# A change to a kernel

A Trainium2 kernel in raw Bass for eight cores. Each change is traced through the code before it is run; then its result is given, and at the end why.

## The inputs

From the reference program:

~~~python
kernel_name = 'mk_sandwich_d1_jaxref_1024_8fa582'
~~~

The reference program's inputs, by name, type and shape, before any split over the cores:

~~~text
L0_attn_x: float32 [8, 4096, 1024]
L0_ffn_slot_init: float32 [64, 1024]
L0_ffn_w1: float32 [2048, 512]
L0_ffn_b1: float32 [512]
L0_ffn_w2: float32 [512, 64]
L0_ffn_b2: float32 [64]
L0_ffn_tau: float32 [1]
L0_ffn_Wih: float32 [3072, 1024]
L0_ffn_Whh: float32 [3072, 1024]
L0_ffn_bih: float32 [3072]
L0_ffn_bhh: float32 [3072]
L0_ffn_wq: float32 [1024, 256]
L0_ffn_bq: float32 [256]
L0_ffn_wk: float32 [1024, 256]
L0_ffn_bk: float32 [256]
L0_ffn_wv: float32 [1024, 1024]
L0_ffn_bv: float32 [1024]
L0_ffn_ln_g: float32 [1024]
L0_ffn_ln_b: float32 [1024]
L0_ffn_wvp: float32 [1024, 1024]
L0_ffn_bvp: float32 [1024]
L0_ffn_wo: float32 [1024, 1024]
L0_ffn_bo: float32 [1024]
~~~

## The kernel

This version passes the check below. Parts that the changes do not touch are left out, as marked.

~~~python
import numpy as np
import ml_dtypes
import concourse.bass as bass
import concourse.mybir as mybir
from concourse.bass_utils import run_bass_kernel_spmd
from contextlib import ExitStack
F32 = mybir.dt.float32
BF16 = mybir.dt.bfloat16
AF = mybir.ActivationFunctionType
OP = mybir.AluOpType
AX = mybir.AxisListType.X
P = 128
NT = 32
NP = NT // 2
D = 1024
H = 512
NS = 64
DQ = 256
EPS = 1e-5
ROOT_EPS = EPS ** 0.5
NCORES = 8
NX1 = 5
NPAIRED = 12
NX3 = 8
GC = 4
NW = 3
NSP = 4
NMID = 3
NCHUNK = 52
NG = NCHUNK // GC
ROWS = ("bhr", "bhz", "bhn", "bir", "biz", "bin", "bv", "bvp", "g", "b", "bo")
NROW = 2 * len(ROWS)
SELECT = {"r": ("bhr", "bir"), "z": ("bhz", "biz"), "hn": ("bhn",), "in": ("bin",), "bv": ("bv",),
          "bvp": ("bvp",), "g": ("g",), "b": ("b",), "bo0": 0, "bo1": 1}
NSEL = len(SELECT)
def _build():
    nc = bass.Bass("TRN2", target_bir_lowering=False, dynamic_dma_scratch_size=4096)
    def din(name, shp, dt=F32):
        return nc.dram_tensor(name, shp, dt, kind="ExternalInput").ap()
    x_d = din("x", [NT * P, D])
    out_d = nc.dram_tensor("out", [NT * P, D], F32, kind="ExternalOutput").ap()
    w1a_d = din("w1a", [GC, P, D])
    w1b_d = din("w1b", [GC, P, D])
    w2_d = din("w2", [P, 4 * NS])
    b1_d = din("b1", [H])
    b2_d = din("b2", [NS])
    tau_d = din("tau", [1])
    st_d = din("slotT", [P, 8 * NS])
    spk_d = din("slotP", [P, H])
    whh_d = din("whh", [3, 2, GC, P, D])
    wmid_d = din("wmid", [NG, GC, P, D])
    x2_d = nc.dram_tensor("x2", [2 * NSP * P, D], F32, kind="Internal").ap()
    rows_d = din("rows", [NROW, H])
    bqk_d = din("bqk", [P, 4])
    cmat_d = din("c_mat", [P, 4 * P], BF16)
    ce2_d = din("c_e2", [P, NT])
    cps_d = din("c_ps", [P, P])
    csel_d = din("c_sel", [NS, NSEL * P], BF16)
    x_r = x_d.rearrange("(j p) c -> p j c", p=P)
    out_r = out_d.rearrange("(j p) c -> p j c", p=P)
    x2_r = x2_d.rearrange("(j p) c -> p j c", p=P)
    def row(ap, n, parts):
        return ap.rearrange("(o j) -> o j", o=1).broadcast_to((parts, n))
    es = ExitStack()
    with es:
        sbt = lambda name, shp, dt=F32: es.enter_context(nc.sbuf_tensor(name, shp, dt))
        sem = lambda name: es.enter_context(nc.semaphore(name))
# ... lines 68 to 81 left out
        r3 = vr
        half = sbt("half", [P, 4])
        nb = sbt("nb", [P, NT])
        tmp = sbt("tmp", [P, 8])
        smT = sbt("smT", [P, 8], BF16)
        smf = sbt("smf", [P, 8])
        crow = sbt("crow", [P, H], BF16)
        brow = sbt("brow", [NS, H], BF16)
        csel = sbt("csel", [NS, NSEL * P], BF16)
        tau = sbt("tau_s", [P, 1])
        itau = sbt("itau", [P, 1])
        dnr = mv[:, 0:1]
        bn6 = sbt("bn6", [P, 24])
        bqk = sbt("bqk_s", [P, 4])
        wsl = sbt("wsl", [P, NW * GC * D], BF16)
        x1b = sbt("x1b", [P, NX1 * D], BF16)
        tri, upr, one, eye = (cmat[:, k * P:(k + 1) * P] for k in range(4))
        R0 = es.enter_context(nc.psum_tensor("R0", [P, D], F32))
        R1 = es.enter_context(nc.psum_tensor("R1", [P, D], F32))
        R2 = es.enter_context(nc.psum_tensor("R2", [P, D], F32))
        R3 = es.enter_context(nc.psum_tensor("R3", [P, D], F32))
        RR = [R0, R1, R2, R3]
        SI = R2[:, 0:H]
        XB = R2[:, H:D].bitcast(BF16)
        BA = R3[:, 0:H]
        BB = R3[:, H:D]
        SPARE = R0[:, H:D]
        DN = R1[:, 0:1]
        ea = ExitStack()
        sba = lambda name, shp, dt=F32: ea.enter_context(nc.sbuf_tensor(name, shp, dt))
# ... lines 112 to 117 left out
        eb = db
# ... lines 119 to 128 left out
        sbm = lambda name, shp, dt=F32: em.enter_context(nc.sbuf_tensor(name, shp, dt))
        msl = sbm("msl", [P, NMID * GC * D], BF16)
        spk = x1b[:, 4 * D:5 * D].bitcast(F32)
        c_ps = sbm("cps", [P, P])
        aT = sbm("aT", [P, NP * P], BF16)
        siT = sbm("siT", [P, H], BF16)
        svd = sbm("svd", [P, D], BF16)
        snb = svd[:, 0:H]
        snT = svd[:, H:D]
        vb = siT
        svT = x1b[:, 4 * D:5 * D]
        svf = wsl[:, 8 * D:10 * D].bitcast(F32)
# ... lines 141 to 144 left out
        sm = sbm("smx", [P, 16])
        st3 = sbm("st3", [P, 4])
        em.close()
        pr = gh[:, 0:H]
        pz = gh[:, H:D]
        hn = gh[:, D:D + H]
        yv = pr
        def xs(j):
            return sb_x[:, j * D:(j + 1) * D]
        def x1s(j):
            return x1b[:, (j % NX1) * D:(j % NX1 + 1) * D]
        def x3s(j):
            return x3b[:, (j % NX3) * D:(j % NX3 + 1) * D]
        def pair(p):
            return sb_x[:, 2 * p * D:2 * (p + 1) * D]
        def slot(g):
            if NW <= g < NW + NSP:
                return pair(g - NW).bitcast(BF16)
            ten, k = ((wsl, g) if g < NW else (x1b, 0) if g == 7 else (msl, g - 8) if g < 11 else (wsl, g - 11))
            return ten[:, k * GC * D:(k + 1) * GC * D]
        def wch(c):
            return slot(c // GC)[:, (c % GC) * D:(c % GC + 1) * D]
        xTv = xT[:].rearrange("p (u c t k) -> p u c t k", u=2, t=2, k=P)
        s_xin = {a: sem(f"xin{a}") for a in (0, 1, *range(2, NT, 2))}
        s_wm = [sem(f"wm{g}") for g in range(NG)]
# ... lines 170 to 173 left out
        (s_st, s_w1a, s_w1b, s_w2, s_cmat, s_e2, s_tau, s_b1, s_b2, s_sel, s_bqk, s_spk, s_ps, s_out) = (
            sem(f"d_{n}") for n in ("st", "w1a", "w1b", "w2", "cmat", "e2", "tau", "b1", "b2", "sel", "bqk",
                                    "spk", "ps", "out"))
        s_set, s_r1, s_s2, s_r3, s_x3 = (sem(n) for n in ("set", "r1", "s2", "r3", "x3"))
        s_x1 = [sem("x1even"), sem("x1odd")]
        s_bn, s_agg, s_var, s_x2, s_xT = (sem(n) for n in ("bn", "agg", "var", "x2", "xT"))
        s_log, s_top, s_low, s_dist, s_wgt, s_al = (sem(n) for n in ("log", "top", "low", "dist", "wgt", "al"))
        s_smT, s_bhi, s_brow, s_itau, s_csum, s_crow = (
            sem(n) for n in ("smT", "bhi", "brow", "itau", "csum", "crow"))
        s_cum, s_tr, s_hA, s_hB, s_lg, s_si, s_gate, s_c0 = (
            sem(n) for n in ("cum", "tr", "hA", "hB", "lg", "si", "gate", "c0"))
        s_sqc, s_sqx, s_gA, s_gB, s_exp, s_gh = (
            sem(n) for n in ("sqc", "sqx", "gA", "gB", "exp", "gh"))
        (s_dn, s_siT0, s_pr, s_pz, s_pn, s_alT, s_snT0, s_qk, s_sc, s_pv, s_ebT0, s_sco, s_gb, s_psm, s_yT0, s_pvp, s_svT0,
         s_po) = (sem("m_" + n) for n in ("dn", "siT0", "pr", "pz", "pn", "alT", "snT0", "qk", "sc", "pv", "ebT0", "sco",
                                          "gb", "psm", "yT0", "pvp", "svT0", "po"))
        (s_siT, s_ebd0, s_gates, s_snT, s_qk1, s_soft, s_norm, s_yT, s_svT, s_mean, s_svd0) = (
            sem("m_" + n) for n in ("siT", "ebd0", "gates", "snT", "qk1", "soft", "norm", "yT", "svT", "mean", "svd0"))
        (s_tr_r, s_tr_z, s_tr_n, s_aT, s_eb, s_vb, s_svb, s_svT1, s_svf, s_svd1, s_yrs) = (
            sem("m_" + n) for n in ("tanh_r", "tanh_z", "tanh_n", "aT", "eb", "vb", "svb", "svT1", "svf", "svd1",
                                    "yrs"))
        s_tp, s_tq, s_tv, s_ts, s_tf = (sem("t_" + n) for n in ("prod", "sqr", "var", "scale", "sum"))
        def group(j):
            return j // 2 if j < NPAIRED else NPAIRED // 2 + (j - NPAIRED) // 4
        def group_size(j):
            return (2 if j % 2 else 0) if j < NPAIRED else (4 if j % 4 == 3 else 0)
        def xin(j):
            return s_xin[j if j < 2 else j - j % 2]
        FIRST, LAST = -4, NP + 6
        SPILL_AT = {4: 0, 5: 1, 6: 2, 7: 3}
        LOAD_AT = {8: (2,), 10: (0, 1), 11: (3,), 12: (4,), 13: (5,), 14: (6,)}
        GATE_AT = {5: 0, 7: 1, 9: 2}
        turns = list(range(2 * NSP, NT)) + list(range(2 * NSP))
        def by4(ap):
            return ap.rearrange("p (t s) -> p t s", s=NS)
        def sp_program(s):
            def load_x(a, n):
                s.dma_start(out=sb_x[:, a * D:(a + n) * D].rearrange("p (j c) -> p j c", c=D),
                            in_=x_r[:, a:a + n, :]).then_inc(s_xin[a], 16)
# ... lines 213 to 222 left out
            for i in range(FIRST, LAST):
                if i == NP:
                    s.dma_start(out=bqk[:], in_=bqk_d).then_inc(s_bqk, 16)
                    s.wait_ge(s_cum, NT)
                    s.dma_start(out=spk, in_=spk_d).then_inc(s_spk, 16)
# ... lines 228 to 239 left out
            s.wait_ge(s_sqx, NT)
            s.dma_start(out=c_ps[:], in_=cps_d).then_inc(s_ps, 16)
            for p in range(NSP):
                s.wait_ge(s_spill[p], 16)
                if p == 0:
                    s.wait_ge(s_pz, 2)
                elif p < 3:
                    s.wait_ge(s_pn, p)
                else:
                    s.wait_ge(s_qk, 1)
                s.wait_ge(s_wm[12], 16)
                s.dma_start(out=pair(p).rearrange("p (j c) -> p j c", c=D),
                            in_=x2_r[:, 2 * p:2 * p + 2, :]).then_inc(s_back[p], 16)
# ... lines 253 to 256 left out
        def pool_program(g):
            def load(name_sem, out, in_):
                g.dma_start(out=out, in_=in_).then_inc(name_sem, 16)
            def load_group(name_sem, out, in_):
                load(name_sem, out.rearrange("p (k c) -> p k c", c=D), in_.rearrange("k p c -> p k c"))
            def load_whh(n):
                for u in range(2):
                    load_group(s_whh[n][u], whh_at[n][:, u * GC * D:(u + 1) * GC * D], whh_d[n, u])
            def stats_pow(j):
                n = group_size(j)
                if n:
                    a = j - n + 1
                    g.wait_ge(s_var, group(j) + 1)
                    g.tensor_tensor(r1[:, a:j + 1], r1[:, a:j + 1], half[:, 0:n], op=OP.pow).then_inc(s_r1, 1)
            def make_x1(j):
                if not 0 <= j < NT:
                    return
                if j % (2 if j < NPAIRED else 4) == 0:
                    g.wait_ge(s_r1, group(j) + 1)
                if j >= NX1:
                    g.wait_ge(s_cum, j - NX1 + 3)
                g.tensor_scalar(x1s(j), xs(j), nm[:, j:j + 1], r1[:, j:j + 1],
                                op0=OP.add, op1=OP.mult).then_inc(s_x1[j % 2], 1)
            def scale2(j):
                if not 0 <= j < NT:
                    return
                g.wait_ge(s_sqc, j + 1)
                g.tensor_tensor(s2[:, j:j + 1], s2[:, j:j + 1], half[:, 0:1], op=OP.pow).then_inc(s_s2, 1)
            def make_x3(j):
# ... lines 286 to 296 left out
                g.tensor_scalar(x3s(j), xs(j), nm[:, j:j + 1], r3[:, j:j + 1],
                                op0=OP.add, op1=OP.mult).then_inc(s_x3, 1)
            load(s_st, sT[:], st_d)
            g.memset(rowf, 0.0).then_inc(s_set, 1)
# ... lines 301 to 309 left out
            for i in range(FIRST, LAST):
# ... lines 311 to 333 left out
                if i > 4 and 2 * i + 7 < NT:
                    stats_pow(2 * i + 7)
                if i <= 4 and 2 * i + 4 >= 0:
                    stats_pow(2 * i + 5 if i < 4 else 2 * i + 7)
                make_x1(2 * i + 4)
            g.wait_ge(s_hA, NP)
            load_group(s_wm[8], slot(8), wmid_d[8])
            g.wait_ge(s_lg, NP)
            load_group(s_wm[9], slot(9), wmid_d[9])
            g.wait_ge(s_si, NT)
            load_group(s_wm[10], slot(10), wmid_d[10])
            for n in (11, 12):
                g.wait_ge(s_pr, n - 10)
                load_group(s_wm[n], slot(n), wmid_d[n])
            g.wait_ge(s_norm, 8)
            g.tensor_tensor(sm[:, 10:11], sm[:, 9:10], half[:, 0:1], op=OP.pow).then_inc(s_yrs, 1)
            for u, j in enumerate(turns):
                g.wait_ge(s_tq, u + 1)
                g.tensor_scalar(s2[:, j:j + 1], sq[:, j:j + 1], EPS, 1.0, op0=OP.add, op1=OP.mult).then_inc(s_tv, 1)
                g.wait_ge(s_tv, u + 1)
                g.tensor_tensor(s2[:, j:j + 1], s2[:, j:j + 1], half[:, 0:1], op=OP.pow).then_inc(s_ts, 1)
        def dve_program(v):
            def stats(j):
                b = bn6[:, (j % 2) * 12:(j % 2) * 12 + 12]
# ... lines 358 to 363 left out
                if n:
# ... lines 365 to 368 left out
                    v.tensor_scalar(nb[:, a:j + 1], mvp[:, :, 0], -1.0 / 32.0, ROOT_EPS / 32.0,
                                    op0=OP.mult, op1=OP.add)
                    v.tensor_scalar(r1[:, a:j + 1], mvp[:, :, 1], EPS, None, op0=OP.add).then_inc(s_var, 1)
            def make_x2(j):
                if not 0 <= j < NT:
                    return
                v.wait_ge(s_s2, j + 1)
                v.scalar_tensor_tensor(xs(j), RR[j % 2][:], s2[:, j:j + 1], xs(j),
                                       op0=OP.mult, op1=OP.add).then_inc(s_x2, 1)
            def evac_t(j):
                if not 0 <= j < NT:
                    return
                v.wait_ge(s_tr, j + 1)
                v.tensor_copy(xTv[:, j // 2 % 2, :, j % 2, :],
                              XB.rearrange("p (c k) -> p c k", k=P)).then_inc(s_xT, 1)
            def top(i):
                if not 0 <= i < NP:
# ... lines 386 to 396 left out
                for t2 in range(2):
                    v.wait_ge(s_top, 2 * i + t2 + 1)
                    v.tensor_scalar(db[:, o + t2 * NS:o + (t2 + 1) * NS], lg[:, t2 * NS:(t2 + 1) * NS],
                                    m8[:, 8 * t2 + 7:8 * t2 + 8], -1e30, op0=OP.is_lt, op1=OP.mult).then_inc(s_low, 1)
                for t2 in range(2):
                    v.wait_ge(s_low, 2 * i + t2 + 1)
# ... lines 403 to 405 left out
            def weigh(i):
                if not (0 <= i < NP and i % 2):
                    return
                k = i // 2
                v.wait_ge(s_exp, k + 1)
                v.tensor_reduce(zb[:], by4(eb[:]), axis=AX, op=OP.add).then_inc(s_wgt, 1)
                v.wait_ge(s_wgt, 2 * k + 1)
                v.reciprocal(rz[:], zb[:]).then_inc(s_wgt, 1)
                v.wait_ge(s_wgt, 2 * k + 2)
                v.tensor_tensor(by4(alpha[:, 4 * k * NS:4 * (k + 1) * NS]), by4(eb[:]),
                                rz[:].unsqueeze(2).broadcast_to((P, 4, NS)), op=OP.mult).then_inc(s_al, 1)
            def slot_mean():
                v.wait_ge(s_st, 16)
                v.tensor_reduce(smf[:], by4(sT[:]), axis=AX, op=OP.add).then_inc(s_smT, 1)
                v.wait_ge(s_smT, 1)
                v.tensor_scalar(smT[:], smf[:], 1.0 / NS, None, op0=OP.mult).then_inc(s_smT, 1)
            def bias_rows():
                v.wait_ge(s_set, 4)
                v.wait_ge(s_rows[0], 16)
                v.wait_ge(s_rows[1], 16)
                v.tensor_copy(brow[0:32, :], rowf[0:32, :]).then_inc(s_brow, 1)
                v.tensor_copy(htb[32:64, H:D], rowf[32:64, :]).then_inc(s_bhi, 1)
                v.wait_ge(s_bhi, 1)
                v.tensor_tensor(brow[32:64, :], rowf[32:64, :], htb[32:64, H:D],
                                op=OP.subtract).then_inc(s_brow, 1)
            def tau_row():
                v.wait_ge(s_tau, 16)
                v.tensor_reduce(tmp[:, 0:1], tau[:], axis=AX, op=OP.max,
                                apply_absolute_value=True).then_inc(s_itau, 1)
                v.wait_ge(s_itau, 1)
                v.tensor_scalar(tmp[:, 1:2], tmp[:, 0:1], 0.1, None, op0=OP.add).then_inc(s_itau, 1)
                v.wait_ge(s_itau, 2)
                v.reciprocal(itau[:], tmp[:, 1:2]).then_inc(s_itau, 1)
            def const_row():
                v.wait_ge(s_c0, 1)
                v.wait_ge(s_b1, 16)
                v.tensor_tensor(b1r, SI[0:NS, :], b1r, op=OP.add).then_inc(s_csum, 1)
                v.wait_ge(s_csum, 1)
                v.tensor_copy(crow[0:1, :], b1r[0:1, :]).then_inc(s_crow, 1)
                v.tensor_copy(htb[32:33, 0:H], b1r[32:33, :]).then_inc(s_csum, 1)
                v.wait_ge(s_csum, 2)
                v.tensor_tensor(crow[32:33, :], b1r[32:33, :], htb[32:33, 0:H],
                                op=OP.subtract).then_inc(s_crow, 1)
            for i in range(FIRST, LAST):
# ... lines 450 to 474 left out
                make_x2(2 * i + 1)
            v.wait_ge(s_dn, 2)
            v.tensor_scalar(dnr, DN, 1e-8, None, op0=OP.add).then_inc(s_siT, 1)
            v.wait_ge(s_siT, 1)
            v.reciprocal(dnr, dnr).then_inc(s_siT, 1)
            v.wait_ge(s_siT, 2)
            v.wait_ge(s_si, NT)
            v.wait_ge(s_sqx, NT)
            v.tensor_scalar(snb, SI, dnr, None, op0=OP.mult).then_inc(s_siT, 1)
            def turned(dst, dup=1):
                xv = XB[:, 0:4 * P].rearrange("p (k h s) -> p k h s", h=2, s=NS)
                return dst.rearrange("p (h k u s) -> p k h u s", h=2, k=4, u=dup)[:, :, :, 0, :], xv
            v.memset(ebd[:], 0.0).then_inc(s_ebd0, 1)
            v.wait_ge(s_siT0, 1)
            v.tensor_copy(*turned(siT[:])).then_inc(s_siT, 1)
            v.wait_ge(s_pr, 2)
            v.wait_ge(s_gh, 3)
            v.tensor_tensor(pr, BA, pr, op=OP.add).then_inc(s_gates, 1)
            v.wait_ge(s_tr_r, 1)
            v.scalar_tensor_tensor(hn, pr, 1.0, hn, op0=OP.add, op1=OP.mult).then_inc(s_gates, 1)
            v.wait_ge(s_pz, 2)
            v.tensor_tensor(pz, BB, pz, op=OP.add).then_inc(s_gates, 1)
            v.wait_ge(s_pn, 2)
            v.wait_ge(s_gates, 2)
            v.scalar_tensor_tensor(hn, hn, 0.5, R0[:, 0:H], op0=OP.mult, op1=OP.add).then_inc(s_gates, 1)
            v.wait_ge(s_tr_z, 1)
            v.tensor_scalar(pr, pz, -0.5, 0.5, op0=OP.mult, op1=OP.add).then_inc(s_gates, 1)
            v.wait_ge(s_spk, 16)
            v.scalar_tensor_tensor(spk, pz, 1.0, spk, op0=OP.add, op1=OP.mult).then_inc(s_gates, 1)
            v.wait_ge(s_tr_n, 1)
            v.wait_ge(s_gates, 5)
            v.tensor_tensor(hn, hn, pr, op=OP.mult).then_inc(s_gates, 1)
            v.wait_ge(s_gates, 7)
            v.scalar_tensor_tensor(snb, spk, 0.5, hn, op0=OP.mult, op1=OP.add).then_inc(s_gates, 1)
            v.wait_ge(s_gates, 8)
            v.scalar_tensor_tensor(hn, spk, 0.5, hn, op0=OP.mult, op1=OP.add).then_inc(s_gates, 1)
            v.wait_ge(s_snT0, 1)
            v.tensor_copy(*turned(snT)).then_inc(s_snT, 1)
            v.wait_ge(s_qk, 1)
            v.wait_ge(s_bqk, 16)
            for k in range(2):
                v.tensor_scalar(qd[:, k * P:(k + 1) * P].rearrange("p (u s) -> p u s", s=NS),
                                R0[:, k * NS:(k + 1) * NS].unsqueeze(1).broadcast_to((P, 2, NS)), bqk[:, k:k + 1],
                                1.0 / 16.0, op0=OP.add, op1=OP.mult).then_inc(s_qk1, 1)
                v.tensor_scalar(kTs[:, k * NS:(k + 1) * NS], R0[:, (2 + k) * NS:(3 + k) * NS], bqk[:, 2 + k:3 + k],
                                None, op0=OP.add).then_inc(s_qk1, 1)
            v.wait_ge(s_sc, 1)
            v.tensor_reduce(sm[:, 0:1], R1[:, H:H + NS], axis=AX, op=OP.max).then_inc(s_soft, 1)
            v.wait_ge(s_soft, 1)
            v.tensor_scalar(sm[:, 1:2], sm[:, 0:1], -1.0, None, op0=OP.mult).then_inc(s_soft, 1)
            v.wait_ge(s_eb, 2)
            v.reciprocal(sm[:, 3:4], sm[:, 2:3]).then_inc(s_soft, 1)
            v.wait_ge(s_ebT0, 1)
            v.tensor_copy(ebT[:], XB[:, 0:P]).then_inc(s_soft, 1)
            v.wait_ge(s_sco, 1)
            v.wait_ge(s_soft, 3)
            v.wait_ge(s_gates, 9)
            v.scalar_tensor_tensor(yv, BB, sm[:, 3:4], hn, op0=OP.mult, op1=OP.add).then_inc(s_norm, 1)
            v.wait_ge(s_norm, 1)
            v.bn_stats(bn6[:, 0:6], yv).then_inc(s_norm, 1)
            v.wait_ge(s_norm, 2)
            v.bn_aggr(st3[:, 0:2], bn6[:, 0:6]).then_inc(s_norm, 1)
            v.wait_ge(s_norm, 3)
            v.tensor_tensor(st3[:, 2:3], st3[:, 0:1], st3[:, 0:1], op=OP.mult).then_inc(s_norm, 1)
            v.wait_ge(s_psm, 1)
            v.tensor_copy(sm[:, 4:7], R1[:, H:H + 3]).then_inc(s_norm, 1)
            v.wait_ge(s_norm, 5)
            v.tensor_scalar(sm[:, 7:8], sm[:, 4:5], -1.0, None, op0=OP.mult).then_inc(s_norm, 1)
            v.wait_ge(s_norm, 6)
            v.scalar_tensor_tensor(sm[:, 8:9], sm[:, 4:5], sm[:, 7:8], sm[:, 6:7],
                                   op0=OP.mult, op1=OP.add).then_inc(s_norm, 1)
            v.wait_ge(s_norm, 7)
            v.scalar_tensor_tensor(sm[:, 9:10], sm[:, 5:6], EPS, sm[:, 8:9],
                                   op0=OP.add, op1=OP.add).then_inc(s_norm, 1)
            v.wait_ge(s_gb, 2)
            v.scalar_tensor_tensor(yv, yv, sm[:, 7:8], SI, op0=OP.add, op1=OP.mult).then_inc(s_norm, 1)
            v.wait_ge(s_norm, 9)
            v.wait_ge(s_yrs, 1)
            v.scalar_tensor_tensor(snb, yv, sm[:, 10:11], R1[:, 0:H], op0=OP.mult, op1=OP.add).then_inc(s_norm, 1)
            v.wait_ge(s_yT0, 1)
            v.tensor_copy(*turned(siT[:])).then_inc(s_yT, 1)
            v.wait_ge(s_svT0, 1)
            v.tensor_copy(*turned(svT, 2)).then_inc(s_svT, 1)
            v.wait_ge(s_svf, 2)
            v.tensor_scalar(sm[:, 13:14], sm[:, 11:12], sm[:, 12:13], -1.0 / D,
                            op0=OP.add, op1=OP.mult).then_inc(s_mean, 1)
            v.wait_ge(s_mean, 1)
            v.tensor_scalar(svd[:, 0:H], svf[:, 0:H], sm[:, 13:14], None, op0=OP.add).then_inc(s_svd0, 1)
            for u, j in enumerate(turns):
                v.wait_ge(s_ts, u + 1)
                if j < 2 * NSP and j % 2 == 0:
                    v.wait_ge(s_back[j // 2], 16)
                v.scalar_tensor_tensor(xs(j), RR[u % 4][:], s2[:, j:j + 1], xs(j),
                                       op0=OP.mult, op1=OP.add).then_inc(s_tf, 1)
        def act_program(a):
            def load(name_sem, out, in_):
                a.dma_start(out=out, in_=in_).then_inc(name_sem, 16)
            def sq_c(j):
                if not 0 <= j < NT:
                    return
                if j == 0:
                    a.wait_ge(s_e2, 16)
                else:
                    a.wait_ge(s_sqc, j)
                a.wait_ge(s_cum, j + 1)
                a.activation(junk[:, 0:D], RR[j % 2][:], AF.Square, scale=1.0 / 32.0, bias=c_e2[:, j:j + 1],
                             accum_out=sq[:, j:j + 1]).then_inc(s_sqc, 1)
            def sq_x(j):
                if not 0 <= j < NT:
                    return
                a.wait_ge(s_x2, j + 1)
                if j:
                    a.wait_ge(s_sqx, j)
                a.activation(junk[:, D:2 * D], xs(j), AF.Square, scale=1.0 / 32.0, bias=nb[:, j:j + 1],
                             accum_out=vr[:, j:j + 1]).then_inc(s_sqx, 1)
            def gelu_a(i):
                if 0 <= i < NP:
                    a.wait_ge(s_hA, i + 1)
                    a.activation(htb[:, 0:H], BA, AF.Gelu).then_inc(s_gA, 1)
            def gelu_b(i):
                if 0 <= i < NP:
                    a.wait_ge(s_hB, i + 1)
                    a.activation(htb[:, H:D], BB, AF.Gelu).then_inc(s_gB, 1)
            def exps(i):
                if not (0 <= i < NP and i % 2):
                    return
                k = i // 2
                a.preload_act_table(AF.Exp)
                if k == 0:
                    a.wait_ge(s_itau, 3)
                a.wait_ge(s_dist, 4 * k + 4)
                a.activation(eb[:], db[:], AF.Exp, scale=itau[:]).then_inc(s_exp, 1)
                if k < NT // 4 - 1:
                    a.preload_act_table(AF.Gelu)
# ... lines 609 to 620 left out
            for i in range(FIRST, LAST):
                sq_c(2 * i)
                gelu_b(i - 3)
                if i in GATE_AT:
                    n = GATE_AT[i]
                    a.wait_ge(s_gate, n + 1)
                    a.activation(gh[:, n * H:(n + 1) * H], BB, AF.Identity).then_inc(s_gh, 1)
                gelu_a(i - 3)
                sq_x(2 * i - 1)
# ... lines 630 to 634 left out
            a.wait_ge(s_gates, 1)
            a.activation(pr, pr, AF.Tanh, scale=0.5).then_inc(s_tr_r, 1)
            a.wait_ge(s_gates, 3)
            a.activation(pz, pz, AF.Tanh, scale=0.5).then_inc(s_tr_z, 1)
            a.wait_ge(s_gates, 4)
            a.activation(hn, hn, AF.Tanh).then_inc(s_tr_n, 1)
            def keep_alpha_t(q):
                a.wait_ge(s_alT, q + 1)
                a.activation(aT[:, 4 * q * P:4 * (q + 1) * P], SPARE.bitcast(BF16)[:, 0:4 * P],
                             AF.Identity).then_inc(s_aT, 1)
            keep_alpha_t(0)
            keep_alpha_t(1)
            keep_alpha_t(2)
            a.wait_ge(s_soft, 2)
            for h in range(2):
                a.activation(ebd[h * NS:(h + 1) * NS, h * NS:(h + 1) * NS], R1[h * NS:(h + 1) * NS, H:H + NS], AF.Exp,
                             bias=sm[h * NS:(h + 1) * NS, 1:2],
                             accum_out=sm[h * NS:(h + 1) * NS, 2:3]).then_inc(s_eb, 1)
            keep_alpha_t(3)
            a.wait_ge(s_pv, 2)
            a.activation(vb[:], BA, AF.Identity).then_inc(s_vb, 1)
            a.wait_ge(s_pvp, 2)
            a.activation(vb[:], BA, AF.Identity).then_inc(s_svb, 1)
            a.wait_ge(s_svT, 1)
            a.activation(svT.rearrange("p (h k u s) -> p k h u s", h=2, k=4, u=2)[:, :, :, 1, :],
                         XB[:, 0:4 * P].rearrange("p (k h s) -> p k h s", h=2, s=NS), AF.Identity).then_inc(s_svT1, 1)
            for h in range(2):
                a.wait_ge(s_po, h + 1)
                a.activation(svf[:, h * H:(h + 1) * H], R0[:, h * H:(h + 1) * H], AF.Identity,
                             accum_out=sm[:, 11 + h:12 + h]).then_inc(s_svf, 1)
            a.wait_ge(s_mean, 1)
            a.activation(svd[:, H:D], svf[:, H:D], AF.Identity, bias=sm[:, 13:14]).then_inc(s_svd1, 1)
            for u, j in enumerate(turns):
                a.wait_ge(s_tp, u + 1)
                if u:
                    a.wait_ge(s_tq, u)
                a.activation(svT, RR[u % 4][:], AF.Square, scale=1.0 / 32.0,
                             accum_out=sq[:, j:j + 1]).then_inc(s_tq, 1)
        def pe_program(e):
            def cumsum(j):
                if not 0 <= j < NT:
                    return
                R = RR[j % 2]
                if j >= 2:
                    e.wait_ge(s_x2, j - 1)
                    for h in range(2):
                        e.matmul(R[:, h * H:(h + 1) * H], upr, x1s(j - 2)[:, h * H:(h + 1) * H],
                                 start=False, stop=False, skip_group_check=True)
                if j >= 1:
                    for h in range(2):
                        e.matmul(R[:, h * H:(h + 1) * H], one, x1s(j - 1)[:, h * H:(h + 1) * H],
                                 start=(j == 1), stop=False, skip_group_check=True)
                else:
                    e.wait_ge(s_cmat, 16)
                e.wait_ge(s_x1[j % 2], j // 2 + 1)
                e.matmul(R[:, 0:H], tri, x1s(j)[:, 0:H], start=(j == 0), stop=True, skip_group_check=True)
                e.matmul(R[:, H:D], tri, x1s(j)[:, H:D], start=(j == 0), stop=True,
                         skip_group_check=True).then_inc(s_cum, 1)
            def trans(j):
                if not 0 <= j < NT:
                    return
                e.wait_ge(s_x3, j + 1)
                if j % 2:
                    e.wait_ge(s_xT, j)
                for dc in range(8):
                    t = e.transpose(XB[:, dc * P:(dc + 1) * P], x3s(j)[:, dc * P:(dc + 1) * P], eye)
                t.then_inc(s_tr, 1)
            def hidden(i, bank, jcs):
                for q, jc in enumerate(jcs):
                    ob = bank[:, q * 2 * P:(q + 1) * 2 * P]
                    for dc in range(8):
                        e.matmul(ob, w1a[:, dc * H + jc * P:dc * H + (jc + 1) * P],
                                 xT[:, (8 * (i % 2) + dc) * 2 * P:(8 * (i % 2) + dc + 1) * 2 * P],
                                 start=(q == 0 and dc == 0), stop=False, skip_group_check=True)
                    if i == 0 and q == 0:
                        e.wait_ge(s_crow, 2)
                    t = e.matmul(ob, crow[:, jc * P:(jc + 1) * P], one.unsqueeze(1).broadcast_to((P, 2, P)),
                                 start=False, stop=True, skip_group_check=True)
                return t
            def hidden_a(i):
                if not 0 <= i < NP:
                    return
                if i >= 1:
                    e.wait_ge(s_dist, 2 * i)
                hidden(i, BA, (0, 1)).then_inc(s_hA, 1)
            def hidden_b(i):
                if not 0 <= i < NP:
                    return
                e.wait_ge(s_xT, 2 * i + 2)
                if i == 0:
                    e.wait_ge(s_w1a, 16)
                if i + 2 in GATE_AT:
                    e.wait_ge(s_gh, GATE_AT[i + 2] + 1)
                hidden(i, BB, (2, 3)).then_inc(s_hB, 1)
            def logits(i):
                if not 0 <= i < NP:
# ... lines 731 to 741 left out
            def slot_in(j):
                if not 0 <= j < NT:
                    return
                if j % 4 == 0:
                    e.wait_ge(s_al, j // 4 + 1)
                for h in range(2):
                    t = e.matmul(SI[h * NS:(h + 1) * NS, :], alpha[:, j * NS:(j + 1) * NS],
                                 x3s(j)[:, h * H:(h + 1) * H], start=(j == 0), stop=(j == NT - 1),
                                 skip_group_check=True)
                t.then_inc(s_si, 1)
            def add_rows(out, what, first=True):
                k = list(SELECT).index(what)
                return e.matmul(out, csel[:, k * P:(k + 1) * P], brow[:], start=first, stop=False,
                                skip_group_check=True)
            def gate_h(g):
# ... lines 757 to 761 left out
                for dc in range(8):
                    if dc % GC == 0:
                        e.wait_ge(s_whh[g][dc // GC], 16)
                    for h in range(2):
                        t = e.matmul(BB[h * NS:(h + 1) * NS, :], sT[:, dc * NS:(dc + 1) * NS],
# ... lines 767 to 769 left out
            def const_sum():
                e.wait_ge(s_w1b, 16)
                e.wait_ge(s_smT, 2)
                for dc in range(8):
                    t = e.matmul(SI[0:NS, :], smT[:, dc:dc + 1].broadcast_to((P, NS)), w1b[:, dc * H:(dc + 1) * H],
                                 start=(dc == 0), stop=(dc == 7))
                t.then_inc(s_c0, 1)
            def busy(n, bank):
                for _ in range(n):
                    e.matmul(bank, one, cmat[:], start=True, stop=True, skip_group_check=True)
            def weight_sum(tiles):
                for j in tiles:
                    for h in range(2):
                        t = e.matmul(DN[h * NS:(h + 1) * NS, :], alpha[:, j * NS:(j + 1) * NS], one[:, 0:1],
                                     start=(j == 0), stop=(j == NT - 1), skip_group_check=True)
                t.then_inc(s_dn, 1)
            for i in range(FIRST, LAST):
                if i == 2:
# ... lines 788 to 800 left out
                cumsum(2 * i + 1)
                logits(i - 3)
                slot_in(2 * i - 10)
                slot_in(2 * i - 9)
                hidden_b(i - 2)
                trans(2 * i - 2)
                cumsum(2 * i + 2)
                hidden_a(i - 2)
            busy(8, SPARE)
            def proj(bank, lhs, c0, done, first=False):
                for dc in range(8):
                    if dc % GC == 0:
                        e.wait_ge(s_wm[(c0 + dc) // GC], 16)
                    for h in range(2):
                        t = e.matmul(bank[h * NS:(h + 1) * NS, :], lhs[:, dc * NS:(dc + 1) * NS],
                                     wch(c0 + dc)[:, h * H:(h + 1) * H], start=(first and dc == 0),
                                     stop=(dc == 7), skip_group_check=True)
                    if dc % GC == GC - 1:
                        t.then_inc(done, 1)
            def alpha_t(q):
                if q:
                    e.wait_ge(s_aT, q)
                for k in range(4):
                    t = e.transpose(SPARE.bitcast(BF16)[:, k * P:(k + 1) * P],
                                    alpha[:, (4 * q + k) * P:(4 * q + k + 1) * P], eye)
                t.then_inc(s_alT, 1)
            def turn(src, done):
                for k in range(4):
                    t = e.transpose(XB[:, k * P:(k + 1) * P], src[:, k * P:(k + 1) * P], eye)
                t.then_inc(done, 1)
            e.wait_ge(s_siT, 3)
            turn(snb, s_siT0)
            e.wait_ge(s_siT, 4)
            proj(BA, siT, 0, s_pr, True)
            proj(BB, siT, 8, s_pz, True)
            add_rows(R0[:, 0:H], "in")
            proj(R0[:, 0:H], siT, 16, s_pn)
            alpha_t(0)
            e.wait_ge(s_gates, 3)
            busy(2, BB)
            alpha_t(1)
            busy(2, BB)
            e.wait_ge(s_gates, 8)
            turn(snb, s_snT0)
            e.wait_ge(s_snT, 1)
            e.wait_ge(s_wm[6], 16)
            for m in range(4):
                for dc in range(8):
                    o = (dc % 2) * H + m * P
                    t = e.matmul(R0[:, m * NS:(m + 1) * NS], wch(24 + dc // 2)[:, o:o + P],
                                 snT[:, dc * NS:(dc + 1) * NS], start=(m == 0 and dc == 0), stop=(dc == 7),
                                 skip_group_check=True)
            t.then_inc(s_qk, 1)
            alpha_t(2)
            busy(3, BB)
            e.wait_ge(s_qk1, 4)
            e.matmul(R1[:, H:H + NS], qd[:, 0:P], kTs[:, 0:NS], start=True, stop=False)
            e.matmul(R1[:, H:H + NS], qd[:, P:2 * P], kTs[:, NS:2 * NS], start=False, stop=True).then_inc(s_sc, 1)
            add_rows(BA, "bv")
            proj(BA, snT, 28, s_pv)
            e.wait_ge(s_eb, 2)
            e.wait_ge(s_ebd0, 1)
            e.transpose(XB[:, 0:P], ebd[:], eye).then_inc(s_ebT0, 1)
            alpha_t(3)
            busy(2, BB)
            e.wait_ge(s_soft, 4)
            e.wait_ge(s_vb, 1)
            e.matmul(BB, ebT[:], vb[:], start=True, stop=True).then_inc(s_sco, 1)
            add_rows(SI, "g").then_inc(s_gb, 1)
            add_rows(R1[:, 0:H], "b").then_inc(s_gb, 1)
            e.wait_ge(s_aT, 4)
            busy(4, SPARE)
            e.wait_ge(s_norm, 4)
            e.wait_ge(s_ps, 16)
            e.matmul(R1[:, H:H + 3], c_ps[:], st3[:, 0:3], start=True, stop=True).then_inc(s_psm, 1)
            busy(14, SPARE)
            e.wait_ge(s_norm, 10)
            turn(snb, s_yT0)
            busy(3, SPARE)
            add_rows(BA, "bvp")
            e.wait_ge(s_yT, 1)
            proj(BA, siT, 36, s_pvp)
            busy(3, SPARE)
            e.wait_ge(s_svb, 1)
            turn(vb, s_svT0)
            busy(4, SPARE)
            for h in range(2):
                add_rows(R0[:, h * H:(h + 1) * H], f"bo{h}")
            e.wait_ge(s_svT, 1)
            e.wait_ge(s_svT1, 1)
            for h in range(2):
                for dc in range(8):
                    if dc % GC == 0:
                        e.wait_ge(s_wm[(44 + dc) // GC], 16)
                    t = e.matmul(R0[:, h * H:(h + 1) * H], svT[:, dc * P:(dc + 1) * P],
                                 wch(44 + dc)[:, h * H:(h + 1) * H], start=False, stop=(dc == 7),
                                 skip_group_check=True)
                t.then_inc(s_po, 1)
            e.wait_ge(s_svd0, 1)
            e.wait_ge(s_svd1, 1)
            for u, j in enumerate(turns):
                R = RR[u % 4]
                r = (j % 2) * NS
                if u >= 4:
# ... lines 905 to 911 left out
        def _(s):
            sp_program(s)
        @blk.gpsimd
        def _(g):
            pool_program(g)
        @blk.vector
        def _(v):
            dve_program(v)
        @blk.scalar
        def _(a):
            act_program(a)
        @blk.tensor
        def _(e):
            pe_program(e)
# ... lines 926 to 944 left out
def _chunks(w):
    return np.ascontiguousarray(w.reshape(8, P, w.shape[1]))
def kernel(**inputs):
# ... lines 948 to 956 left out
    wqk = np.concatenate([f["wq"], f["wk"]], axis=1)
    wmid = np.concatenate(
        [_chunks(np.ascontiguousarray(wihT[:, g * D:(g + 1) * D])) for g in range(3)]
        + [wqk.reshape(4, 2, P, H).transpose(0, 2, 1, 3).reshape(4, P, D)]
        + [_chunks(f[k]) for k in ("wv", "wvp", "wo")], axis=0)
    shared = {
        "w1a": two(f["w1"][:D]), "w1b": two(f["w1"][D:]), "w2": pm(f["w2"]),
        "b1": f["b1"], "b2": f["b2"], "tau": f["tau"],
        "slotT": pm(np.ascontiguousarray(f["slot_init"].T)),
        "slotP": np.concatenate([f["slot_init"][:, :H], f["slot_init"][:, H:]], axis=0),
        "whh": np.stack([_chunks(whhT[:, g * D:(g + 1) * D]) for g in range(3)]).reshape(3, 2, GC, P, D),
        "wmid": np.ascontiguousarray(wmid).reshape(NG, GC, P, D),
        "rows": np.concatenate([f["bhh"], f["bih"]] + [f[k] for k in ("bv", "bvp", "ln_g", "ln_b", "bo")])
        .reshape(NROW, H),
        "bqk": np.ascontiguousarray(np.concatenate([f["bq"].reshape(2, P), f["bk"].reshape(2, P)]).T),
        "c_mat": cm, "c_e2": e2, "c_ps": ps, "c_sel": sel,
    }
    in_maps = [dict(shared, x=np.ascontiguousarray(x[c])) for c in range(NCORES)]
    res = run_bass_kernel_spmd(nc, in_maps, core_ids=list(range(NCORES)))
    return np.stack([r["out"] for r in res.results], axis=0)
~~~

## The check

Each version is built for the chip and then run in the instruction-level simulator with its race detector on. The run must end, and the outputs must be finite and agree with the reference within bounds. A version can fail by a data race, a semaphore race, a deadlock, NaN or inf, wrong values, a read of memory that it has not written, or a refusal by the build. The simulator fills memory that was never written with NaN and refuses most reads of bytes that still belong to an earlier tile.

## Change 1, to the kernel above

~~~diff
--- before.py
+++ after.py
@@ -28,10 +28,10 @@
 NMID = 3
 NCHUNK = 52
 NG = NCHUNK // GC
-ROWS = ("bhr", "bhz", "bhn", "bir", "biz", "bin", "bv", "bvp", "g", "b", "bo")
+ROWS = ("bhr", "bhz", "bhn", "bir", "biz", "bin", "bv", "g", "b", "bo")
 NROW = 2 * len(ROWS)
 SELECT = {"r": ("bhr", "bir"), "z": ("bhz", "biz"), "hn": ("bhn",), "in": ("bin",), "bv": ("bv",),
-          "bvp": ("bvp",), "g": ("g",), "b": ("b",), "bo0": 0, "bo1": 1}
+          "g": ("g",), "b": ("b",), "bo0": 0, "bo1": 1}
 NSEL = len(SELECT)
 def _build():
     nc = bass.Bass("TRN2", target_bir_lowering=False, dynamic_dma_scratch_size=4096)
@@ -51,7 +51,7 @@
     wmid_d = din("wmid", [NG, GC, P, D])
     x2_d = nc.dram_tensor("x2", [2 * NSP * P, D], F32, kind="Internal").ap()
     rows_d = din("rows", [NROW, H])
-    bqk_d = din("bqk", [P, 4])
+    bqk_d = din("bqk", [P, 12])
     cmat_d = din("c_mat", [P, 4 * P], BF16)
     ce2_d = din("c_e2", [P, NT])
     cps_d = din("c_ps", [P, P])
@@ -92,7 +92,7 @@
         itau = sbt("itau", [P, 1])
         dnr = mv[:, 0:1]
         bn6 = sbt("bn6", [P, 24])
-        bqk = sbt("bqk_s", [P, 4])
+        bqk = sbt("bqk_s", [P, 12])
         wsl = sbt("wsl", [P, NW * GC * D], BF16)
         x1b = sbt("x1b", [P, NX1 * D], BF16)
         tri, upr, one, eye = (cmat[:, k * P:(k + 1) * P] for k in range(4))
@@ -184,13 +184,12 @@
             sem(n) for n in ("cum", "tr", "hA", "hB", "lg", "si", "gate", "c0"))
         s_sqc, s_sqx, s_gA, s_gB, s_exp, s_gh = (
             sem(n) for n in ("sqc", "sqx", "gA", "gB", "exp", "gh"))
-        (s_dn, s_siT0, s_pr, s_pz, s_pn, s_alT, s_snT0, s_qk, s_sc, s_pv, s_ebT0, s_sco, s_gb, s_psm, s_yT0, s_pvp, s_svT0,
-         s_po) = (sem("m_" + n) for n in ("dn", "siT0", "pr", "pz", "pn", "alT", "snT0", "qk", "sc", "pv", "ebT0", "sco",
-                                          "gb", "psm", "yT0", "pvp", "svT0", "po"))
+        (s_dn, s_siT0, s_pr, s_pz, s_pn, s_alT, s_snT0, s_qk, s_sc, s_pv, s_ebT0, s_sco, s_gb, s_psm, s_yT0, s_pvp, s_po) = (sem("m_" + n) for n in ("dn", "siT0", "pr", "pz", "pn", "alT", "snT0", "qk", "sc", "pv", "ebT0", "sco",
+                                          "gb", "psm", "yT0", "pvp", "po"))
         (s_siT, s_ebd0, s_gates, s_snT, s_qk1, s_soft, s_norm, s_yT, s_svT, s_mean, s_svd0) = (
             sem("m_" + n) for n in ("siT", "ebd0", "gates", "snT", "qk1", "soft", "norm", "yT", "svT", "mean", "svd0"))
-        (s_tr_r, s_tr_z, s_tr_n, s_aT, s_eb, s_vb, s_svb, s_svT1, s_svf, s_svd1, s_yrs) = (
-            sem("m_" + n) for n in ("tanh_r", "tanh_z", "tanh_n", "aT", "eb", "vb", "svb", "svT1", "svf", "svd1",
+        (s_tr_r, s_tr_z, s_tr_n, s_aT, s_eb, s_vb, s_msq, s_svf, s_svd1, s_yrs) = (
+            sem("m_" + n) for n in ("tanh_r", "tanh_z", "tanh_n", "aT", "eb", "vb", "msq", "svf", "svd1",
                                     "yrs"))
         s_tp, s_tq, s_tv, s_ts, s_tf = (sem("t_" + n) for n in ("prod", "sqr", "var", "scale", "sum"))
         def group(j):
@@ -345,7 +344,7 @@
             for n in (11, 12):
                 g.wait_ge(s_pr, n - 10)
                 load_group(s_wm[n], slot(n), wmid_d[n])
-            g.wait_ge(s_norm, 8)
+            g.wait_ge(s_norm, 6)
             g.tensor_tensor(sm[:, 10:11], sm[:, 9:10], half[:, 0:1], op=OP.pow).then_inc(s_yrs, 1)
             for u, j in enumerate(turns):
                 g.wait_ge(s_tq, u + 1)
@@ -481,10 +480,11 @@
             v.wait_ge(s_si, NT)
             v.wait_ge(s_sqx, NT)
             v.tensor_scalar(snb, SI, dnr, None, op0=OP.mult).then_inc(s_siT, 1)
-            def turned(dst, dup=1):
+            def turned(dst):
                 xv = XB[:, 0:4 * P].rearrange("p (k h s) -> p k h s", h=2, s=NS)
-                return dst.rearrange("p (h k u s) -> p k h u s", h=2, k=4, u=dup)[:, :, :, 0, :], xv
+                return dst.rearrange("p (h k s) -> p k h s", h=2, k=4), xv
             v.memset(ebd[:], 0.0).then_inc(s_ebd0, 1)
+            v.memset(st3[:, 3:4], EPS).then_inc(s_ebd0, 1)
             v.wait_ge(s_siT0, 1)
             v.tensor_copy(*turned(siT[:])).then_inc(s_siT, 1)
             v.wait_ge(s_pr, 2)
@@ -537,24 +537,25 @@
             v.wait_ge(s_norm, 3)
             v.tensor_tensor(st3[:, 2:3], st3[:, 0:1], st3[:, 0:1], op=OP.mult).then_inc(s_norm, 1)
             v.wait_ge(s_psm, 1)
-            v.tensor_copy(sm[:, 4:7], R1[:, H:H + 3]).then_inc(s_norm, 1)
+            v.tensor_scalar(sm[:, 7:8], R1[:, H:H + 1], -1.0, None, op0=OP.mult).then_inc(s_norm, 1)
             v.wait_ge(s_norm, 5)
-            v.tensor_scalar(sm[:, 7:8], sm[:, 4:5], -1.0, None, op0=OP.mult).then_inc(s_norm, 1)
-            v.wait_ge(s_norm, 6)
-            v.scalar_tensor_tensor(sm[:, 8:9], sm[:, 4:5], sm[:, 7:8], sm[:, 6:7],
+            v.wait_ge(s_msq, 1)
+            v.scalar_tensor_tensor(sm[:, 9:10], R1[:, H:H + 1], sm[:, 7:8], sm[:, 8:9],
                                    op0=OP.mult, op1=OP.add).then_inc(s_norm, 1)
-            v.wait_ge(s_norm, 7)
-            v.scalar_tensor_tensor(sm[:, 9:10], sm[:, 5:6], EPS, sm[:, 8:9],
-                                   op0=OP.add, op1=OP.add).then_inc(s_norm, 1)
             v.wait_ge(s_gb, 2)
             v.scalar_tensor_tensor(yv, yv, sm[:, 7:8], SI, op0=OP.add, op1=OP.mult).then_inc(s_norm, 1)
-            v.wait_ge(s_norm, 9)
+            v.wait_ge(s_norm, 7)
             v.wait_ge(s_yrs, 1)
             v.scalar_tensor_tensor(snb, yv, sm[:, 10:11], R1[:, 0:H], op0=OP.mult, op1=OP.add).then_inc(s_norm, 1)
             v.wait_ge(s_yT0, 1)
             v.tensor_copy(*turned(siT[:])).then_inc(s_yT, 1)
-            v.wait_ge(s_svT0, 1)
-            v.tensor_copy(*turned(svT, 2)).then_inc(s_svT, 1)
+            for m in range(2):
+                v.wait_ge(s_pvp, m + 1)
+                v.tensor_tensor(svT[:, m * GC * P:(m + 1) * GC * P].rearrange("p (k u s) -> p k u s", u=2, s=NS),
+                                BA[:, m * GC * NS:(m + 1) * GC * NS].rearrange("p (k s) -> p k s", s=NS)
+                                .unsqueeze(2).broadcast_to((P, GC, 2, NS)),
+                                bqk[:, 4 + m * GC:4 + (m + 1) * GC].unsqueeze(2).unsqueeze(3)
+                                .broadcast_to((P, GC, 2, NS)), op=OP.add).then_inc(s_svT, 1)
             v.wait_ge(s_svf, 2)
             v.tensor_scalar(sm[:, 13:14], sm[:, 11:12], sm[:, 12:13], -1.0 / D,
                             op0=OP.add, op1=OP.mult).then_inc(s_mean, 1)
@@ -650,14 +651,11 @@
                 a.activation(ebd[h * NS:(h + 1) * NS, h * NS:(h + 1) * NS], R1[h * NS:(h + 1) * NS, H:H + NS], AF.Exp,
                              bias=sm[h * NS:(h + 1) * NS, 1:2],
                              accum_out=sm[h * NS:(h + 1) * NS, 2:3]).then_inc(s_eb, 1)
-            keep_alpha_t(3)
             a.wait_ge(s_pv, 2)
             a.activation(vb[:], BA, AF.Identity).then_inc(s_vb, 1)
-            a.wait_ge(s_pvp, 2)
-            a.activation(vb[:], BA, AF.Identity).then_inc(s_svb, 1)
-            a.wait_ge(s_svT, 1)
-            a.activation(svT.rearrange("p (h k u s) -> p k h u s", h=2, k=4, u=2)[:, :, :, 1, :],
-                         XB[:, 0:4 * P].rearrange("p (k h s) -> p k h s", h=2, s=NS), AF.Identity).then_inc(s_svT1, 1)
+            keep_alpha_t(3)
+            a.wait_ge(s_psm, 2)
+            a.activation(sm[:, 8:9], BA[:, 0:1], AF.Identity).then_inc(s_msq, 1)
             for h in range(2):
                 a.wait_ge(s_po, h + 1)
                 a.activation(svf[:, h * H:(h + 1) * H], R0[:, h * H:(h + 1) * H], AF.Identity,
@@ -807,8 +805,8 @@
                 cumsum(2 * i + 2)
                 hidden_a(i - 2)
             busy(8, SPARE)
-            def proj(bank, lhs, c0, done, first=False):
-                for dc in range(8):
+            def proj(bank, lhs, c0, done, a=0, b=8, first=False):
+                for dc in range(a, b):
                     if dc % GC == 0:
                         e.wait_ge(s_wm[(c0 + dc) // GC], 16)
                     for h in range(2):
@@ -828,18 +826,18 @@
                 for k in range(4):
                     t = e.transpose(XB[:, k * P:(k + 1) * P], src[:, k * P:(k + 1) * P], eye)
                 t.then_inc(done, 1)
+            add_rows(R0[:, 0:H], "in")
             e.wait_ge(s_siT, 3)
             turn(snb, s_siT0)
             e.wait_ge(s_siT, 4)
-            proj(BA, siT, 0, s_pr, True)
-            proj(BB, siT, 8, s_pz, True)
-            add_rows(R0[:, 0:H], "in")
+            proj(BA, siT, 0, s_pr, first=True)
+            proj(BB, siT, 8, s_pz, first=True)
             proj(R0[:, 0:H], siT, 16, s_pn)
             alpha_t(0)
             e.wait_ge(s_gates, 3)
             busy(2, BB)
             alpha_t(1)
-            busy(2, BB)
+            add_rows(BA, "bv")
             e.wait_ge(s_gates, 8)
             turn(snb, s_snT0)
             e.wait_ge(s_snT, 1)
@@ -852,12 +850,11 @@
                                  skip_group_check=True)
             t.then_inc(s_qk, 1)
             alpha_t(2)
-            busy(3, BB)
+            proj(BA, snT, 28, s_pv, 0, GC)
             e.wait_ge(s_qk1, 4)
             e.matmul(R1[:, H:H + NS], qd[:, 0:P], kTs[:, 0:NS], start=True, stop=False)
             e.matmul(R1[:, H:H + NS], qd[:, P:2 * P], kTs[:, NS:2 * NS], start=False, stop=True).then_inc(s_sc, 1)
-            add_rows(BA, "bv")
-            proj(BA, snT, 28, s_pv)
+            proj(BA, snT, 28, s_pv, GC, 8)
             e.wait_ge(s_eb, 2)
             e.wait_ge(s_ebd0, 1)
             e.transpose(XB[:, 0:P], ebd[:], eye).then_inc(s_ebT0, 1)
@@ -869,29 +866,37 @@
             add_rows(SI, "g").then_inc(s_gb, 1)
             add_rows(R1[:, 0:H], "b").then_inc(s_gb, 1)
             e.wait_ge(s_aT, 4)
+            e.wait_ge(s_ps, 16)
+            e.wait_ge(s_ebd0, 2)
+            e.matmul(BA[:, 0:1], c_ps[:], st3[:, 3:4], start=True, stop=False, skip_group_check=True)
             busy(4, SPARE)
+            e.wait_ge(s_norm, 3)
+            e.matmul(R1[:, H:H + 1], c_ps[:], st3[:, 0:1], start=True, stop=True).then_inc(s_psm, 1)
+            e.matmul(BA[:, 0:1], c_ps[:], st3[:, 1:2], start=False, stop=False, skip_group_check=True)
             e.wait_ge(s_norm, 4)
-            e.wait_ge(s_ps, 16)
-            e.matmul(R1[:, H:H + 3], c_ps[:], st3[:, 0:3], start=True, stop=True).then_inc(s_psm, 1)
-            busy(14, SPARE)
-            e.wait_ge(s_norm, 10)
-            turn(snb, s_yT0)
-            busy(3, SPARE)
-            add_rows(BA, "bvp")
-            e.wait_ge(s_yT, 1)
-            proj(BA, siT, 36, s_pvp)
-            busy(3, SPARE)
-            e.wait_ge(s_svb, 1)
-            turn(vb, s_svT0)
-            busy(4, SPARE)
+            e.matmul(BA[:, 0:1], c_ps[:], st3[:, 2:3], start=False, stop=True, skip_group_check=True).then_inc(s_psm, 1)
+            busy(8, SPARE)
             for h in range(2):
                 add_rows(R0[:, h * H:(h + 1) * H], f"bo{h}")
-            e.wait_ge(s_svT, 1)
-            e.wait_ge(s_svT1, 1)
+            e.wait_ge(s_norm, 8)
+            turn(snb, s_yT0)
+            busy(3, BB)
+            e.wait_ge(s_wm[9], 16)
+            e.wait_ge(s_wm[10], 16)
+            e.wait_ge(s_yT, 1)
+            for m in range(8):
+                for dc in range(8):
+                    t = e.matmul(BA[:, m * NS:(m + 1) * NS], wch(36 + dc)[:, m * P:(m + 1) * P],
+                                 siT[:, dc * NS:(dc + 1) * NS], start=(m == 0 and dc == 0), stop=(dc == 7),
+                                 skip_group_check=True)
+                if m % GC == GC - 1:
+                    t.then_inc(s_pvp, 1)
+            busy(2, BB)
             for h in range(2):
                 for dc in range(8):
                     if dc % GC == 0:
                         e.wait_ge(s_wm[(44 + dc) // GC], 16)
+                        e.wait_ge(s_svT, dc // GC + 1)
                     t = e.matmul(R0[:, h * H:(h + 1) * H], svT[:, dc * P:(dc + 1) * P],
                                  wch(44 + dc)[:, h * H:(h + 1) * H], start=False, stop=(dc == 7),
                                  skip_group_check=True)
@@ -966,9 +971,9 @@
         "slotP": np.concatenate([f["slot_init"][:, :H], f["slot_init"][:, H:]], axis=0),
         "whh": np.stack([_chunks(whhT[:, g * D:(g + 1) * D]) for g in range(3)]).reshape(3, 2, GC, P, D),
         "wmid": np.ascontiguousarray(wmid).reshape(NG, GC, P, D),
-        "rows": np.concatenate([f["bhh"], f["bih"]] + [f[k] for k in ("bv", "bvp", "ln_g", "ln_b", "bo")])
+        "rows": np.concatenate([f["bhh"], f["bih"]] + [f[k] for k in ("bv", "ln_g", "ln_b", "bo")])
         .reshape(NROW, H),
-        "bqk": np.ascontiguousarray(np.concatenate([f["bq"].reshape(2, P), f["bk"].reshape(2, P)]).T),
+        "bqk": np.ascontiguousarray(np.concatenate([f["bq"].reshape(2, P), f["bk"].reshape(2, P), f["bvp"].reshape(8, P)]).T),
         "c_mat": cm, "c_e2": e2, "c_ps": ps, "c_sel": sel,
     }
     in_maps = [dict(shared, x=np.ascontiguousarray(x[c])) for c in range(NCORES)]
~~~

### Trace

1. The hunks, in order.
 - ROWS and SELECT lose "bvp", so NROW is 20; `bqk` grows to [P, 12].
 - Semaphores s_svT0, s_svb and s_svT1 go; s_msq comes.
 - Pool's pow waits for s_norm 6 instead of 8.
 - `turned` loses `dup`; a memset of `st3[:, 3:4]` to EPS makes a second s_ebd0 increment.
 - The DVE norm chain shrinks to 8 increments; svT is now made by two `tensor_tensor` reads of BA on s_pvp 1 and 2.
 - ACT moves `keep_alpha_t(3)` after vb, loses the svb and svT1 work, and copies BA[:, 0:1] to sm[:, 8:9].
 - PE: `proj` takes a range; the "in" and "bv" rows move earlier; statistics go to R1[:, H] and BA[:, 0]; the wvp product is made transposed into BA; the bo rows move earlier.
 - Host: rows and bqk are repacked.

2. Rows. bhh gives 6 rows of H, bih 6, and bv, ln_g, ln_b, bo 2 each: 20 = NROW. The order follows ROWS. The construction of c_sel is left out, so its use of SELECT is not judged. `bqk[p, 4+m]` is bvp[m*128+p], matching an output chunk with 128 features on partitions.

3. Does the early `add_rows(R0[:, 0:H], "in")` overwrite a live cumsum? The last R0 reader is make_x2(30). PE ran `trans(31)` first, which waits for `s_x3` 32; x3 comes from the xs written by make_x2, and its statistics come from sq_x, which waits for `s_x2`. The body of make_x3 is partly left out, but `busy(8, SPARE)` stands after the same wait. No later start=True reaches this bank before `proj(R0..., 16)`: busy writes R0's other bank. R0 is free.

4. "bv" into BA before s_gates 8. BA's reader is `v.tensor_tensor(pr, BA, pr...)`, s_gates 1, and PE has passed `e.wait_ge(s_gates, 3)`. The split proj raises s_pv to 1 after dc 3 and to 2 after dc 7; ACT waits for 2. Bits set by the rows survive, because the matmuls between target R2, R0 and R1. Order holds.

5. Can the moved `keep_alpha_t(3)` cause a deadlock? ACT needs s_pv 2, which PE issues before `e.wait_ge(s_eb, 2)`; ACT has already made s_eb 2 before it waits for s_pv. vb follows, then alpha_t(3), which needs only s_aT 3. PE then waits for s_vb 1 and s_aT 4, both reachable. No cycle.

6. The EPS column. `st3` lies in the middle allocation, over unseen early buffers. The memset follows DVE waits on s_si NT and s_sqx NT, so the early matmuls and squares are done. PE waits for s_ebd0 2 before reading column 3. The c_ps values are left out, but the old formula used its outputs as means, so a column sums to 1 and BA[:, 0] receives EPS, then the mean variance, then the mean square.

7. BA[:, 0:1] start=True: is ACT still reading BA for vb? PE waited for s_vb 1 before the BB product. Statistics: bn_aggr is s_norm 3 and the square is 4; PE waits for 3 before columns 0 and 1, and for 4 before column 2. DVE reads R1's upper bank on s_psm 1 while PE writes BA, a different bank. ACT reads BA only on s_psm 2, when no BA write remains until after s_norm 8.

8. Norm counts: sm7 is 5, sm9 is 6, yv is 7, snb is 8. Pool waits for 6 and reads sm9; DVE waits for 7; PE waits for 8. sm9 waits for s_msq 1 and has only one PSUM tensor input. The counts close.

9. bo rows now precede the yT turn. R0's lower half was last read for qd and kTs, s_qk1 4; the upper half by ACT, s_aT 4. The following busy calls use BB, whose reader finished at s_norm 1, so the bo rows are not overwritten.

10. The new wvp product. PE runs m = 0..7, dc = 0..7, with output `BA[:, m*NS:(m+1)*NS]`. `BA = R3[:, 0:H]` is 512 fp32, 2048 bytes: exactly one bank, all 128 partitions. At m=0, dc=0 start=True; every other column's first write finds its bit clear and overwrites. At m=3, dc=7, s_pvp becomes 1, and PE goes directly to m=4, dc=0, writing BA[:, 256:320]. No wait stands between m=3 and m=4.

11. DVE, m=0: `v.wait_ge(s_pvp, m + 1)` passes at 1, then `tensor_tensor` reads BA[:, 0:256]. What keeps PE out of the bank during this read? PE's next waits are `s_wm[11]` and `s_svT` 1, both after m=7, dc=7 has been issued. There remain 4*8 = 32 matmuls into columns 256..511 while DVE reads columns 0..255. Bytes are disjoint, but the bank and all four quadrants are the same. The Trainium skill's page on PSUM states that a TensorE write and a VectorE read of one bank and quadrant at once raise a collision, even at disjoint columns, and that the hardware does not arbitrate. Nothing orders the read with the m=4..7 writes.

12. Could the overlap fail to occur? DVE at this point has nothing but this wait: its previous instruction made s_yT, on which PE's product depended. It therefore starts as soon as s_pvp reaches 1, while PE still has 32 queued matmuls. The overlap is the natural schedule.

13. Remaining places. The m=1 read comes at s_pvp 2, after the last BA write; `busy(2, BB)` is in the other bank. svT's layout, chunk k then u then s, matches `svT[:, dc*P:(dc+1)*P]`; PE waits for s_svT 1 before dc 0 and for 2 before dc 4. The DVE write of svT's second half is on other bytes than PE's first reads. `svf` still waits for s_po, with R0's halves in separate banks.

14. Weighing: the counts, values and moved rows close. The one unordered pair is DVE's read of BA's first half against PE's writes to its second half, in one bank. The forecast is a PSUM bank conflict reported as a data race at the first svT addition.

Verdict before the run: it fails with a data race (chance of passing: 14 in 100).

### Result

The version failed with a data race.

~~~text
PsumBankConflict: PSUM bank conflict (core 0): DVE READ(R3) and the earlier PE WRITE(R3) both use PSUM bank 6, partitions 0-31, and nothing orders them: the earlier instruction is PE instruction #1573 and engine DVE is only synchronized with PE instructions through #1546.
Prior Instruction I-3642 :  PE Matmult out=[dt.float32@R3_set+448:[[1024, 128], [1, 64]]] in=[dt.bfloat16@siT_set+128:[[512, 128], [1, 64]], dt.bfloat16@msl_set+7040:[[12288, 128], [1, 128]]] start_tensor_calc=False stop_tensor_calc=False tile_size=(128, 128) tile_position=(0, 0) 
Current Instruction I-1342 : DVE TensorTensor out=[dt.bfloat16@x1b_set+4096:[[5120, 128], [1, 512]]] in=[dt.float32@R3_set:[[1024, 128], [64, 4], [0, 2], [1, 64]], dt.float32@bqk_s_set+4:[[12, 128], [1, 4], [0, 2], [0, 64]]] op=AluOpType.add  update:S[m_svT]++1
~~~

## Trying a fix

Step 11 found this: DVE's first read of R3's bank 6 is ordered only through PE #1546 (m=3, dc=7), while #1573 is m=7, dc=2. The second half needs another bank; SI is free after `s_norm` 8 and spares `busy(2, BB)`.

~~~diff
--- before.py
+++ after.py
@@ -553,5 +553,5 @@
                 v.wait_ge(s_pvp, m + 1)
                 v.tensor_tensor(svT[:, m * GC * P:(m + 1) * GC * P].rearrange("p (k u s) -> p k u s", u=2, s=NS),
-                                BA[:, m * GC * NS:(m + 1) * GC * NS].rearrange("p (k s) -> p k s", s=NS)
+                                (BA, SI)[m][:, 0:GC * NS].rearrange("p (k s) -> p k s", s=NS)
                                 .unsqueeze(2).broadcast_to((P, GC, 2, NS)),
                                 bqk[:, 4 + m * GC:4 + (m + 1) * GC].unsqueeze(2).unsqueeze(3)
@@ -887,6 +887,7 @@
             for m in range(8):
                 for dc in range(8):
-                    t = e.matmul(BA[:, m * NS:(m + 1) * NS], wch(36 + dc)[:, m * P:(m + 1) * P],
-                                 siT[:, dc * NS:(dc + 1) * NS], start=(m == 0 and dc == 0), stop=(dc == 7),
+                    t = e.matmul((BA, SI)[m // GC][:, (m % GC) * NS:(m % GC + 1) * NS],
+                                 wch(36 + dc)[:, m * P:(m + 1) * P],
+                                 siT[:, dc * NS:(dc + 1) * NS], start=(m % GC == 0 and dc == 0), stop=(dc == 7),
                                  skip_group_check=True)
                 if m % GC == GC - 1:
~~~

DVE reads BA while PE writes SI, and reads SI only at `s_pvp` 2. SI's old reader is `s_norm` 7, before PE's wait for 8, and the start at m=4 clears its stale bits. PE waits for `s_svT` 2 before the final product's dc 4, hence before the turns reuse R2 and R3. Semaphore counts and space stay unchanged. The remaining risk is a later fault hidden by this one, in left-out lines or in the repacked constants; it looks small. Chance of passing: 87 in 100.

The patched version passed the check.

The run confirms that the two-bank split passes and that the check finds no other fault behind this one; the patched version was not run on a chip. The patch cures the fault without adding a wait: DVE's first addition may still overlap the matmuls of m=4..7, now in another bank. It gives up nothing of the change and only occupies `SI`, idle there. No printed line shows a second place to mend.

## Why change 1 failed

The rule is the PSUM page's collision rule: it goes by bank and quadrant, so disjoint columns do not help. In the original kernel the product's only reader, ACT's copy into `vb`, waited for `s_pvp` 2, after the whole product.

A run on the chip would be harmed if the accesses overlap: by the skill page it raises PSUM_COLLISION and reads mostly return wrong data (not run).

The trace in hindsight. The forecast was right. Step 11 decided it, and step 12 showed why the overlap is natural. Step 3 relied on `trans(31)`, whose call is left out. Step 6 inferred the column sums of c_ps from the old formula. The passing run of the patched version supports the count and value closures in steps 2 to 9, since the patch leaves those lines alone, the filler calls named in step 9 included.

To carry over. When a product is split so that a consumer starts on its first half, check that the producer's remaining matmuls either write another PSUM bank (or quadrant), not merely other columns, or wait for the consumer's read; then check that filler matmuls avoid each of these banks until it has been read.
